# A change to a kernel

A Trainium2 kernel in Tile. Each change is traced through the code before it is run; then its result is given, and at the end why.

## The kernel

This version passes the check below.

~~~python
from contextlib import ExitStack
import numpy as np
import concourse.bass as bass
import concourse.tile as tile
from concourse import mybir
from concourse.masks import make_identity
from concourse._compat import with_exitstack
F32 = mybir.dt.float32
F32R = mybir.dt.float32r
U8 = mybir.dt.uint8
AF = mybir.ActivationFunctionType
ALU = mybir.AluOpType
AX = mybir.AxisListType
PSUM = bass.MemoryType.PSUM
P = 128
FMAX = float(np.finfo(np.float32).max)
@with_exitstack
def decoder_layer(
    ctx: ExitStack,
    tc: tile.TileContext,
    x: bass.AP,
    cx: bass.AP,
    qw: bass.AP,
    qs: bass.AP,
    kw: bass.AP,
    ks: bass.AP,
    vw: bass.AP,
    vs: bass.AP,
    ow: bass.AP,
    os_: bass.AP,
    wqd: bass.AP,
    wqk: bass.AP,
    wkvd: bass.AP,
    wvu: bass.AP,
    u1: bass.AP,
    v1: bass.AP,
    u2: bass.AP,
    v2: bass.AP,
    b1: bass.AP,
    b2: bass.AP,
    out: bass.AP,
):
    nc = tc.nc
    B, S, E = x.shape
    NT = B * S // P
    TB = S // P
    EC = E // P
    H, KVH, HD = 32, 8, 32
    KVD = KVH * HD
    XH, XD = 16, 64
    R = u1.shape[1]
    RC = R // P
    INTER = u2.shape[0]
    NF = (INTER + P - 1) // P
    FULL = INTER // P
    LAST = INTER - FULL * P
    xf = x.rearrange("b (t p) e -> (b t) p e", p=P)
    cf = cx.rearrange("b (t p) e -> (b t) p e", p=P)
    of = out.rearrange("b (t p) e -> (b t) p e", p=P)
    const = ctx.enter_context(tc.tile_pool(name="const", bufs=1, side="left"))
    stat = ctx.enter_context(tc.tile_pool(name="stat", bufs=1, side="left"))
    small = ctx.enter_context(tc.tile_pool(name="small", bufs=4, side="left"))
    dram = ctx.enter_context(tc.tile_pool(name="dram", bufs=1, space=bass.MemoryType.DRAM))
    wt = ctx.enter_context(tc.tile_pool(name="weights", bufs=1, side="right"))
    psA = ctx.enter_context(tc.tile_pool(name="psA", bufs=2, space=PSUM))
    psB = ctx.enter_context(tc.tile_pool(name="psB", bufs=1, space=PSUM))
    pss = ctx.enter_context(tc.tile_pool(name="pss", bufs=4, space=PSUM))
    pso = ctx.enter_context(tc.tile_pool(name="pso", bufs=1, space=PSUM))
    xin = ctx.enter_context(tc.tile_pool(name="x_in", bufs=4, side="left"))
    wk_ = ctx.enter_context(tc.tile_pool(name="work", bufs=1, side="left"))
    ident = const.tile([P, P], F32, name="ident")
    make_identity(nc, ident)
    ones = const.tile([P, P], F32, name="ones")
    nc.gpsimd.memset(ones, 1.0)
    mhalf = const.tile([P, TB], F32, name="mhalf")
    nc.gpsimd.memset(mhalf, -0.5)
    sel = const.tile([8, TB, P], F32, name="sel")
    nc.gpsimd.memset(sel, 1.0)
    for t in range(TB):
        nc.gpsimd.affine_select(
            sel[:, t, :], sel[:, t, :], [[1, P]], ALU.is_ge, 0.0,
            base=4 * t * 32, channel_multiplier=-32,
        )
        nc.gpsimd.affine_select(
            sel[:, t, :], sel[:, t, :], [[-1, P]], ALU.is_ge, 0.0,
            base=31 - 4 * t * 32, channel_multiplier=32,
        )
    x1 = dram.tile([NT, P, E], F32, name="x1")
    x2 = dram.tile([NT, P, E], F32, name="x2")
    dve, act = nc.vector.tensor_copy, nc.scalar.copy
    turn = [0]
    def bank(shape, name):
        turn[0] += 1
        if turn[0] % 3 == 1:
            return psB.tile(shape, F32, tag="psB", name=name)
        return psA.tile(shape, F32, tag="psA", name=name)
    def moments(mv, j, xs):
        st = small.tile([P, 2, 6], F32, tag="st", name="st")
        for h in range(2):
            nc.vector.bn_stats(st[:, h, :], xs[:, h * 512 : (h + 1) * 512])
        nc.vector.bn_aggr(mv[:, j, :], st.rearrange("p a b -> p (a b)"))
    def inv_std(rs, mv):
        nc.gpsimd.tensor_scalar_add(rs, mv[:, :, 1], 1e-5)
        nc.gpsimd.tensor_tensor(rs, rs, mhalf[:, : rs.shape[1]], ALU.pow)
    idle, credit = [], [0.0]
    def need(st):
        while not st.ready:
            idle.pop(0)()
    def statistics(st, mv, rs, tiles, first=False):
        st.ready = False
        def piece(j, h):
            if h == 0:
                st.six = small.tile([P, 2, 6], F32, tag="st", name="st")
            nc.vector.bn_stats(st.six[:, h, :], tiles[j][:, h * 512 : (h + 1) * 512])
            if h == 1:
                nc.vector.bn_aggr(mv[:, j, :], st.six.rearrange("p a b -> p (a b)"))
                if j == TB - 1:
                    inv_std(rs, mv)
                    st.ready = True
        pieces = [lambda j=j, h=h: piece(j, h) for j in range(TB) for h in range(2)]
        idle[:] = pieces + idle if first else idle + pieces
    mv2 = [stat.tile([P, TB, 2], F32, name=f"mv2_{b}") for b in range(B)]
    rs2 = [stat.tile([P, TB], F32, name=f"rs2_{b}") for b in range(B)]
    mv3 = [stat.tile([P, TB, 2], F32, name=f"mv3_{b}") for b in range(B)]
    rs3 = [stat.tile([P, TB], F32, name=f"rs3_{b}") for b in range(B)]
    def normed_half(x_, mv, rs, h):
        xn = wk_.tile([P, 512], F32, tag="xn", name="xn", bufs=2)
        nc.vector.tensor_scalar(
            xn, x_[:, h * 512 : (h + 1) * 512], mv, rs, ALU.subtract, ALU.mult
        )
        return xn
    def four_T(src, name):
        ps = bank([P, 4, P], name)
        for k in range(4):
            nc.tensor.transpose(ps[:, k, :], src[:, k * P : (k + 1) * P], ident)
        return ps
    class State:
        pass
    later, ripe = [], []
    def settle():
        now = list(ripe)
        ripe[:] = later
        later.clear()
        for f in now:
            f()
    class Part:
        def __init__(self, us, main, ahead=None):
            self.us, self.main, self.todo = us, main, ahead
        def ahead(self):
            if self.todo is not None:
                self.todo()
                self.todo = None
    queue = []
    def run_part():
        settle()
        p = queue.pop(0)
        p.ahead()
        if queue:
            queue[0].ahead()
        p.main()
        credit[0] += p.us
        while idle and credit[0] > 1.7:
            credit[0] -= 1.7
            idle.pop(0)()
        if not idle:
            credit[0] = 0.0
    qT_w = [wt.tile([P, EC, P], F32R, tag=f"qw{c}", name=f"qT_w{c}") for c in range(EC)]
    kT_w = wt.tile([P, EC, KVD], F32R, tag="kw", name="kT_w")
    vT_w = wt.tile([P, EC, KVD], F32R, tag="vw", name="vT_w")
    oT_w = wt.tile([P, EC, E], F32R, tag="ow", name="oT_w")
    v_sc = wt.tile([P, KVD], F32, tag="v_sc", name="v_sc")
    o_sc = wt.tile([P, E], F32, tag="o_sc", name="o_sc")
    def load_x(b):
        out = []
        for t in range(TB):
            xs = xin.tile([P, E], F32, tag="xin", name="xs")
            nc.sync.dma_start(xs, xf[b * TB + t])
            out.append(xs)
        return out
    xb, xr = {}, {}
    prow = wk_.tile([20, P], F32, tag="z", name="prow", bufs=2)
    for gh in range(2):
        nc.sync.dma_start(
            prow[gh * 4 : (gh + 1) * 4, :].rearrange("r (j d) -> r j d", d=HD),
            qs[gh * 512 : (gh + 1) * 512].rearrange("(j r d) -> r j d", j=4, r=4),
        )
    nc.sync.dma_start(prow[8:10, :], ks.rearrange("(c p) -> c p", p=P))
    nc.sync.dma_start(prow[10:12, :], vs.rearrange("(c p) -> c p", p=P))
    nc.sync.dma_start(prow[12:20, :], os_.rearrange("(c p) -> c p", p=P))
    pcol = wt.tile([P, 20], F32, name="pcol")
    ps = bank([P, 20], "ps_p")
    nc.tensor.transpose(ps, prow, ident[:20, :20])
    nc.vector.tensor_copy(pcol, ps)
    scol = wt.tile([P, 20], F32, name="scol")
    blocks = []
    def block(put, t, col, w, q=False, o=False):
        a = State()
        a.put, a.t, a.col, a.rows, a.q, a.o = put, t, col, w, q, o
        blocks.append(a)
    def columns(dst, t):
        return lambda e0: dst[:, e0 : e0 + 4, t * P : (t + 1) * P]
    for t in range(2):
        block(columns(kT_w, t), t, 8 + t, kw)
    for c in range(2):
        block(columns(qT_w[c], 0), c, c, qw, q=True)
    for t in range(2):
        block(columns(vT_w, t), t, 10 + t, vw)
    for c in range(2, EC):
        block(columns(qT_w[c], 0), c, c, qw, q=True)
    for t in range(EC):
        block(columns(oT_w, t), t, 12 + t, ow, o=True)
    room = ["oh1a", "oh1b", "ol1a", "ol1b", "oh0b", "ol0b", "oh0a", "ol0a"]
    where = room + room[:6] + room[:4] + room[:2]
    after = {}
    for i in range(len(room), len(where)):
        last = max(k for k in range(i) if where[k] == where[i])
        after.setdefault(last, []).append(i)
    def weight_load(i):
        a = blocks[i]
        a.w = wk_.tile([P, E], F32, tag=where[i], name="w")
        if a.q:
            gh, r = a.t // 4, a.t % 4
            for j in range(4):
                r0 = ((gh * 4 + j) * 4 + r) * HD
                nc.sync.dma_start(a.w[j * HD : (j + 1) * HD, :], a.rows[r0 : r0 + HD, :])
        elif a.o:
            rows = a.rows[a.t * P : (a.t + 1) * P, :]
            for c in range(EC):
                nc.sync.dma_start(
                    a.w[:, c * P : (c + 1) * P].rearrange("p (j d) -> p j d", d=HD),
                    rows.rearrange("p (g j r d) -> p g r j d", g=2, j=4, r=4)[:, c // 4, c % 4],
                )
        else:
            nc.sync.dma_start(a.w, a.rows[a.t * P : (a.t + 1) * P, :])
    def weight_sum(i):
        a = blocks[i]
        total = small.tile([P, 1], F32, tag="rs", name="total")
        nc.vector.tensor_reduce(total, a.w, AX.X, ALU.add, apply_absolute_value=True)
        s = small.tile([P, 1], F32, tag="s", name="s")
        nc.vector.tensor_scalar(s, total, 1.0 / E, 1e-8, ALU.mult, ALU.max)
        nc.gpsimd.tensor_scalar_mul(total, total, 0.0)
        nc.gpsimd.tensor_add(s, s, total)
        nc.gpsimd.tensor_mul(scol[:, a.col : a.col + 1], s, pcol[:, a.col : a.col + 1])
    def weight_turn(i):
        a = blocks[i]
        for h in range(2):
            nc.scalar.activation(
                a.put(4 * h), four_T(a.w[:, h * 512 : (h + 1) * 512], "ps_w"), AF.Sign
            )
    def weight_next(i):
        weight_turn(i)
        weight_sum(i)
        for k in after.get(i, []):
            weight_load(k)
    def scale_part(col0, n, dst):
        box = {}
        def ahead():
            box["dg"] = wk_.tile([P, n, P], F32, tag="xn", name="dg", bufs=2)
            for k in range(n):
                nc.gpsimd.tensor_scalar_mul(
                    box["dg"][:, k, :], ident, scol[:, col0 + k : col0 + k + 1]
                )
        def main():
            ps = bank([P, n, P], "ps_d")
            for k in range(n):
                nc.tensor.matmul(ps[:, k, :], ones, box["dg"][:, k, :], start=True, stop=True)
            nc.vector.tensor_copy(dst, ps.rearrange("p k c -> p (k c)"))
        return Part(0.3 * n, main, ahead)
    def weight(i):
        return Part(1.1, lambda: weight_next(i))
    def split(hi, lo, src):
        nc.scalar.copy(hi, src)
        nc.vector.tensor_sub(lo, src, hi)
    def nan_to_num(dst, y, shape, then):
        fin = wk_.tile(shape, U8, tag="fin", name="fin", bufs=2)
        tmp = wk_.tile(shape, F32, tag="z", name="tmp", bufs=2)
        nc.vector.tensor_scalar(dst, y, 0.0, 1e6, ALU.max, ALU.min)
        nc.gpsimd.tensor_scalar(tmp, y, 0.0, -1e6, ALU.min, ALU.max)
        nc.gpsimd.tensor_add(dst, dst, tmp)
        nc.vector.tensor_scalar(fin, y, 0.0, 0.0, ALU.mult, ALU.is_equal)
        def finish():
            nc.vector.copy_predicated(dst, fin, y)
            if then is not None:
                then()
        later.append(finish)
    def ln_parts(st, b):
        def ahead(q):
            t, h = q // 2, q % 2
            need(st)
            st.xn = getattr(st, "xn", {})
            st.xn[q] = normed_half(xb[b][t], st.mv[:, t, 0:1], st.rs[:, t : t + 1], h)
        def main(q):
            t, h = q // 2, q % 2
            if q == 0:
                st.xh = wk_.tile([P, EC, S], F32R, tag="xh", name="xh")
                st.xl = wk_.tile([P, EC, S], F32R, tag="xl", name="xl")
            ps = four_T(st.xn.pop(q), "ps_t")
            e4, t4 = slice(h * 4, (h + 1) * 4), slice(t * P, (t + 1) * P)
            split(st.xh[:, e4, t4], st.xl[:, e4, t4], ps)
        return [Part(0.5, lambda q=q: main(q), lambda q=q: ahead(q)) for q in range(2 * TB)]
    def ln_moments(st, b):
        st.mv = small.tile([P, TB, 2], F32, tag="mv1", name="mv1")
        st.rs = small.tile([P, TB], F32, tag="rs1", name="rs1")
        statistics(st, st.mv, st.rs, xb[b], first=True)
    def proj_T(st, w, col0, dst, then=None):
        box = {}
        def main(i):
            if i == 0:
                box["ps"] = bank([P, 2, S], "ps_q")
                box["y"] = wk_.tile([P, 2, S], F32, tag="y", name="y", bufs=2)
            ps, y = box["ps"], box["y"]
            for e in range(EC):
                for x_ in (st.xh, st.xl):
                    nc.tensor.matmul(
                        ps[:, i, :],
                        w(i, e),
                        x_[:, e, :],
                        start=(e == 0 and x_ is st.xh),
                        stop=(e == EC - 1 and x_ is st.xl),
                    )
            if i == 1:
                for k in range(2):
                    nc.scalar.activation(
                        y[:, k, :], ps[:, k, :], AF.Copy,
                        scale=scol[:, col0 + k : col0 + k + 1],
                    )
                nan_to_num(dst(), y, [P, 2, S], then)
        return [Part(2.0, lambda i=i: main(i)) for i in range(2)]
    def first_chunk(st, w, col, dst, scale=None):
        ps = bank([P, S], "ps_q1")
        for e in range(EC):
            for x_ in (st.xh, st.xl):
                nc.tensor.matmul(
                    ps, w(e), x_[:, e, :],
                    start=(e == 0 and x_ is st.xh),
                    stop=(e == EC - 1 and x_ is st.xl),
                )
        y = wk_.tile([P, S], F32, tag="y", name="y1", bufs=2)
        nc.scalar.activation(y, ps, AF.Copy, scale=scol[:, col : col + 1])
        fin = wk_.tile([P, S], U8, tag="fin", name="fin", bufs=2)
        tmp = wk_.tile([P, S], F32, tag="z", name="tmp", bufs=2)
        nc.vector.tensor_scalar(dst, y, 0.0, 1e6, ALU.max, ALU.min)
        nc.vector.tensor_scalar(tmp, y, 0.0, -1e6, ALU.min, ALU.max)
        nc.vector.tensor_scalar(fin, y, 0.0, 0.0, ALU.mult, ALU.is_equal)
        nc.vector.tensor_add(dst, dst, tmp)
        nc.vector.copy_predicated(dst, fin, y)
        if scale is not None:
            nc.vector.tensor_scalar_mul(dst, dst, scale)
    def q_parts(st, c0):
        return proj_T(
            st, lambda i, e: qT_w[c0 + i][:, e, :], c0, lambda: st.qT[:, c0 : c0 + 2, :]
        )
    K_SCALE = float(1.0 / np.sqrt(np.float32(HD)))
    def k_parts(st):
        def dst():
            st.kT = wk_.tile([P, 2, S], F32, tag="kT", name="kT", bufs=2)
            st.qT = wk_.tile([P, EC, S], F32, tag="qT", name="qT", bufs=2)
            return st.kT
        def then():
            nc.vector.tensor_scalar_mul(st.kT, st.kT, K_SCALE)
        return proj_T(st, lambda i, e: kT_w[:, e, i * P : (i + 1) * P], 8, dst, then)
    def v_parts(st):
        box = {}
        def main(t):
            if t == 0:
                box["ps"] = bank([P, TB, KVD], "ps_v")
                box["y"] = wk_.tile([P, TB, KVD], F32, tag="y", name="y", bufs=2)
            ps, y = box["ps"], box["y"]
            for e in range(EC):
                for x_ in (st.xh, st.xl):
                    nc.tensor.matmul(
                        ps[:, t, :],
                        x_[:, e, t * P : (t + 1) * P],
                        vT_w[:, e, :],
                        start=(e == 0 and x_ is st.xh),
                        stop=(e == EC - 1 and x_ is st.xl),
                    )
            if t == TB - 1:
                for k in range(TB):
                    nc.vector.tensor_mul(y[:, k, :], ps[:, k, :], v_sc)
                st.v = wk_.tile([P, TB, KVD], F32, tag="v", name="v", bufs=2)
                nan_to_num(st.v, y, [P, TB, KVD], None)
        return [Part(2.0, lambda t=t: main(t)) for t in range(TB)]
    def o_parts(st, t, h):
        b = st.b
        g = b * TB + t
        box = {}
        def main(half):
            if half == 0:
                box["ps"] = bank([P, 512], "ps_o")
            ps = box["ps"]
            for c in range(half * EC // 2, (half + 1) * EC // 2):
                for o_ in (st.oh, st.ol):
                    nc.tensor.matmul(
                        ps,
                        o_[c // 4][:, c % 4, t * P : (t + 1) * P],
                        oT_w[:, c, h * 512 : (h + 1) * 512],
                        start=(c == 0 and o_ is st.oh),
                        stop=(c == EC - 1 and o_ is st.ol),
                    )
            if half:
                y = wk_.tile([P, 512], F32, tag="y", name="y", bufs=2)
                nc.vector.tensor_mul(y, ps, o_sc[:, h * 512 : (h + 1) * 512])
                z = wk_.tile([P, 512], F32, tag="z", name="z", bufs=2)
                def then():
                    xs = xr[b][t][:, h * 512 : (h + 1) * 512]
                    nc.gpsimd.tensor_add(xs, xs, z)
                    if h == 1:
                        later.append(leave)
                def leave():
                    nc.gpsimd.dma_start(x1[g], xr[b][t])
                    if t == TB - 1:
                        statistics(xts[b], mv2[b], rs2[b], xr[b])
                nan_to_num(z, y, [P, 512], then)
        return [Part(2.0, lambda i=i: main(i)) for i in range(2)]
    def turned(p):
        ps = bank([P, TB, S], "ps_pt")
        for k in range(TB):
            for t in range(TB):
                nc.tensor.transpose(
                    ps[:, k, t * P : (t + 1) * P], p[:, t, k * P : (k + 1) * P], ident
                )
        pT = wk_.tile([P, TB, S], F32, tag="pT", name="pT", bufs=4)
        nc.scalar.copy(pT, ps)
        return pT
    class Self:
        def __init__(self, st, c):
            self.st, self.c = st, c
        def scores(self):
            st, c = self.st, self.c
            s = [pss.tile([P, TB, S], F32, tag="pss", name="s") for _ in range(4)]
            for t in range(TB):
                for j in range(4):
                    p0 = 32 * j
                    nc.tensor.matmul(
                        s[j][:, t, :],
                        st.qT[p0 : p0 + 32, c, t * P : (t + 1) * P],
                        st.kT[p0 : p0 + 32, c // 4, :],
                        start=True,
                        stop=True,
                    )
            return s
        def sums(self):
            self.po = pso.tile([P, 2, S], F32, tag="pso", name="po")
            nc.tensor.transpose(self.po[:8, 1, :P], self.sm.rearrange("p t j -> p (t j)"), ident)
            self.rT = wk_.tile([8, P], F32, tag="rT", name="rT")
            nc.vector.tensor_copy(self.rT, self.po[:8, 1, :P])
        def weighted(self, pTs):
            for k in range(TB):
                for j in range(4):
                    g, p0 = 4 * (self.c // 4) + j, 32 * j
                    nc.tensor.matmul(
                        self.po[p0 : p0 + 32, 0, :],
                        self.st.v[:, k, g * HD : (g + 1) * HD],
                        pTs[j][:, k, :],
                        start=(k == 0),
                        stop=(k == TB - 1),
                    )
        def early(self):
            for t in range(TB):
                nc.tensor.matmul(
                    self.po[:, 1, t * P : (t + 1) * P], sel[:, t, :], self.rT,
                    start=True, stop=True,
                )
            self.rb = wk_.tile([P, S], F32, tag="rb", name="rb")
            nc.scalar.copy(self.rb, self.po[:, 1, :])
        def late(self):
            st, c = self.st, self.c
            if c == 0:
                i = st.b % 2
                st.oh, st.ol = [
                    [wk_.tile([P, 4, S], F32R, tag=f"{n}{i}{h}", name=n) for h in "ab"]
                    for n in ("oh", "ol")
                ]
            nc.vector.tensor_mul(self.rb, self.po[:, 0, :], self.rb)
            split(st.oh[c // 4][:, c % 4, :], st.ol[c // 4][:, c % 4, :], self.rb)
    class Cross:
        def __init__(self, st, c):
            self.st, self.c = st, c
        def scores(self):
            st, c = self.st, self.c
            s = [pss.tile([P, TB, S], F32, tag="pss", name="s") for _ in range(4)]
            for i in range(2):
                for t in range(TB):
                    for j in range(2):
                        p0 = XD * j
                        nc.tensor.matmul(
                            s[2 * i + j][:, t, :],
                            st.cqk[p0 : p0 + XD, 2 * c + i, t * P : (t + 1) * P],
                            st.ckv[p0 : p0 + XD, :],
                            start=True,
                            stop=True,
                        )
            return s
        def sums(self):
            pass
        def weighted(self, pTs):
            self.po = pso.tile([P, 2, S], F32, tag="pso", name="po")
            for i in range(2):
                for k in range(TB):
                    for j in range(2):
                        nc.tensor.matmul(
                            self.po[XD * j : XD * (j + 1), i, :],
                            self.st.ckvT[:, k, :],
                            pTs[2 * i + j][:, k, :],
                            start=(k == 0),
                            stop=(k == TB - 1),
                        )
        def early(self):
            self.ol = wk_.tile([P, 2, S], F32, tag=("oh0a", "oh0b")[self.c % 2], name="ol")
            nc.vector.tensor_copy(self.ol, self.po)
        def late(self):
            ps = bank([P, TB, 4 * XD], "ps_o")
            for t in range(TB):
                for i in range(2):
                    nc.tensor.matmul(
                        ps[:, t, i * P : (i + 1) * P],
                        self.ol[:, i, t * P : (t + 1) * P],
                        xw.wvu[:, 2 * self.c + i, :],
                        start=True,
                        stop=True,
                    )
            y = wk_.tile([P, TB, 4 * XD], F32, tag="y", name="y", bufs=2)
            nc.vector.tensor_mul(
                y.rearrange("p t (h d) -> p (t h) d", h=4),
                ps.rearrange("p t (h d) -> p (t h) d", h=4),
                self.sm.rearrange("p t h -> p (t h)").unsqueeze(2).to_broadcast([P, 4 * TB, XD]),
            )
            for t in range(TB):
                xs = self.st.x[t][:, self.c * 4 * XD : (self.c + 1) * 4 * XD]
                nc.gpsimd.tensor_add(xs, xs, y[:, t, :])
    def step(cur, prev, parts, extra=None):
        s = cur.scores()
        nm = small.tile([P, 4, TB], F32, tag="nm", name="nm")
        cur.sm = small.tile([P, TB, 4], F32, tag="sm", name="sm")
        due = prev.prev if prev is not None else None
        if due is not None:
            due.early()
        pTs = []
        for j in range(4):
            nc.vector.tensor_reduce(nm[:, j, :], s[j], AX.X, ALU.max, negate=True)
            if prev is not None:
                pTs.append(turned(prev.p[j]))
        for p in queue[: min(parts, 2)]:
            p.ahead()
        if due is not None:
            due.late()
        cur.p, cur.prev = [], prev
        exps = []
        def exp(j, t):
            if t == 0:
                cur.p.append(wk_.tile([P, TB, S], F32, tag="p", name="p", bufs=4))
            nc.scalar.activation(
                cur.p[j][:, t, :], s[j][:, t, :], AF.Exp,
                bias=nm[:, j, t : t + 1], accum_out=cur.sm[:, t, j : j + 1],
            )
        exps = [(j, t) for j in range(4) for t in range(TB)]
        pe, sc = 0.0, 1.0
        for k in range(parts):
            pe += queue[0].us
            while exps and sc < pe:
                exp(*exps.pop(0))
                sc += 0.49
            run_part()
            if k == 0 and prev is not None:
                prev.sums()
            if k == 0 and extra is not None:
                extra()
        for e in exps:
            exp(*e)
        if not parts:
            if prev is not None:
                prev.sums()
            if extra is not None:
                extra()
        nc.vector.reciprocal(cur.sm, cur.sm)
        if prev is not None:
            prev.weighted(pTs)
            prev.prev = None
        return cur
    xw = State()
    xs_of = {}
    def cross_weights():
        w = wt.tile([P, 2, E], F32, tag="kw", name="w_down")
        xw.wqd = w[:, 0, :].rearrange("p (e l) -> p e l", e=EC)
        xw.wkvd = w[:, 1, :].rearrange("p (e a l) -> p e a l", e=EC, a=2)
        w = wt.tile([P, 2, E], F32, tag="vw", name="w_up")
        xw.wqk = w[:, 0, :]
        xw.wvu = w[:, 1, :].rearrange("p (i c) -> p i c", i=EC)
        nc.gpsimd.memset(w[:, 1, :], 0.0)
        nc.sync.dma_start(xw.wqd, wqd.rearrange("(e p) l -> p e l", p=P))
        nc.sync.dma_start(xw.wqk, wqk)
        for i in range(2):
            nc.sync.dma_start(xw.wkvd[:, :, i, :], wkvd.rearrange("(e p) l -> p e l", p=P))
        for j in range(2):
            nc.sync.dma_start(
                xw.wvu[XD * j : XD * (j + 1), :, XD * j : XD * (j + 1)],
                wvu.rearrange("l (i j d) -> l i j d", j=2, d=XD)[:, :, j, :],
            )
    def cross_x(st):
        st.x = []
        if st.b >= 3:
            need(fbs[(st.b - 3) // 2].half[(st.b - 3) % 2])
        for t in range(TB):
            xs = wt.tile([P, E], F32, tag=f"qw{2 * (st.b % 3) + t}", name="x1t")
            nc.sync.dma_start(xs, x1[st.b * TB + t])
            st.x.append(xs)
    def cross_c(st):
        st.c = []
        for t in range(TB):
            c = wt.tile([P, E], F32, tag=f"qw{6 + t}", name="c")
            nc.sync.dma_start(c, cf[st.b * TB + t])
            st.c.append(c)
    def ctx_parts(st, copies):
        def main(q):
            t, h = q // 2, q % 2
            if q == 0:
                st.cT = wk_.tile([P, EC, S], F32, tag="xh", name="cT")
            ps = four_T(st.c[t][:, h * 512 : (h + 1) * 512], "ps_c")
            copies[h](st.cT[:, h * 4 : (h + 1) * 4, t * P : (t + 1) * P], ps)
        return [Part(0.5, lambda q=q: main(q)) for q in range(2 * TB)]
    def ckv_part(st):
        def main():
            ps = bank([P, S], "ps_k")
            for e in range(EC):
                nc.tensor.matmul(
                    ps,
                    xw.wkvd[:, e].rearrange("p a l -> p (a l)"),
                    st.cT[:, e, :],
                    start=(e == 0),
                    stop=(e == EC - 1),
                )
            both = wk_.tile([P, 2, S], F32, tag="kT", name="ckv", bufs=2)
            st.ckv = both[:, 0, :]
            st.ckvT = both[:, 1, 0:P].rearrange("p (k l) -> p k l", k=TB)
            nc.vector.tensor_copy(st.ckv, ps)
        return [Part(3.5, main)]
    def ckvT_part(st):
        def main():
            ps = bank([P, TB, XD], "ps_kt")
            for k in range(TB):
                nc.tensor.transpose(
                    ps[:, k, :], st.ckv[0:XD, k * P : (k + 1) * P], ident[0:XD, 0:XD]
                )
            nc.vector.tensor_copy(st.ckvT, ps)
        return [Part(0.3, main)]
    def lnx_parts(st):
        def ahead(q):
            t, h = q // 2, q % 2
            need(st)
            st.xn = getattr(st, "xn", {})
            st.xn[q] = normed_half(st.x[t], mv2[st.b][:, t, 0:1], rs2[st.b][:, t : t + 1], h)
        def main(q):
            t, h = q // 2, q % 2
            if q == 0:
                st.xT = wk_.tile([P, EC, S], F32, tag="xl", name="xT")
            ps = four_T(st.xn.pop(q), "ps_t")
            dve(st.xT[:, h * 4 : (h + 1) * 4, t * P : (t + 1) * P], ps)
        return [Part(0.5, lambda q=q: main(q), lambda q=q: ahead(q)) for q in range(2 * TB)]
    def cq_part(st):
        def main():
            ps = bank([P, S], "ps_q")
            for e in range(EC):
                nc.tensor.matmul(
                    ps, xw.wqd[:, e, :], st.xT[:, e, :], start=(e == 0), stop=(e == EC - 1)
                )
            st.cq = wk_.tile([P, S], F32, tag="v", name="cq", bufs=2)
            nc.vector.tensor_scalar_mul(st.cq, ps, 1.0 / 8.0)
        return [Part(3.5, main)]
    def cqk_parts(st, copies):
        def main(i):
            if i == 0:
                st.cqk = wk_.tile([P, EC, S], F32, tag="qT", name="cqk", bufs=2)
            ps = bank([P, 2, S], "ps_qk")
            for k in range(2):
                c = 2 * i + k
                nc.tensor.matmul(
                    ps[:, k, :], xw.wqk[:, c * P : (c + 1) * P], st.cq, start=True, stop=True
                )
            copies[i % 2](st.cqk[:, 2 * i : 2 * i + 2, :], ps)
        return [Part(0.9, lambda i=i: main(i)) for i in range(EC // 2)]
    def x_leave(st):
        for t in range(TB):
            nc.gpsimd.dma_start(x2[st.b * TB + t], st.x[t])
        statistics(fbs[st.b // 2].half[st.b % 2], mv3[st.b], rs3[st.b], st.x)
    BT = 2 * TB
    W = BT * P
    NB = NT // BT
    fw = State()
    def v1_of(r, i, f, n):
        if r == 0:
            return fw.v1a[:, i * INTER + f * P : i * INTER + f * P + n]
        return fw.v1b[i][f // 8][:, (f % 8) * P : (f % 8) * P + n]
    def ffn_load_a():
        w = wt.tile([P, EC * E], F32, tag="ow", name="w_ffn")
        fw.v1a = w[:, 0 : 2 * INTER]
        fw.u1 = w[:, 2 * INTER : 2 * INTER + EC * R].rearrange("p (e r) -> p e r", e=EC)
        nc.sync.dma_start(fw.u1, u1.rearrange("(e p) r -> p e r", p=P))
        nc.sync.dma_start(fw.v1a, v1[0:P, :])
        fw.b2 = wt.tile([P, E], F32, tag="o_sc", name="b2_sb")
        nc.sync.dma_start(fw.b2, b2.partition_broadcast(P))
    def ffn_load_b():
        tags = ["oh1a", "oh1b", "ol1a", "ol1b", "ol0a", "ol0b"]
        fw.v1b = []
        for i in range(2):
            row = []
            for k in range(3):
                n = min(1024, INTER - k * 1024)
                w = wk_.tile([P, 1024], F32, tag=tags[i * 3 + k], name="v1b")
                c0 = i * INTER + k * 1024
                nc.sync.dma_start(w[:, 0:n], v1[P : 2 * P, c0 : c0 + n])
                row.append(w)
            fw.v1b.append(row)
    def ffn_bias_load():
        fw.b1_row = wk_.tile([2 * NF, P], F32, tag="rT", name="b1_row")
        nc.gpsimd.memset(fw.b1_row, 0.0)
        for i in range(2):
            nc.sync.dma_start(
                fw.b1_row[i * NF : i * NF + FULL, :],
                b1[i * INTER : i * INTER + FULL * P].rearrange("(c p) -> c p", p=P),
            )
            if LAST:
                nc.sync.dma_start(
                    fw.b1_row[i * NF + FULL : i * NF + FULL + 1, 0:LAST],
                    b1[i * INTER + FULL * P : (i + 1) * INTER].unsqueeze(0),
                )
    def ffn_bias():
        ps = bank([P, 2 * NF], "ps_b")
        nc.tensor.transpose(ps, fw.b1_row, ident[: 2 * NF, : 2 * NF])
        fw.b1 = wt.tile([P, 2 * NF], F32, tag="v_sc", name="b1_col")
        nc.vector.tensor_copy(fw.b1, ps)
    fw.u2 = []
    def u2_load(k, tile):
        w = tile.rearrange("p (f r) -> p f r", r=R)
        f0 = 4 * k
        n = min(4, FULL - f0)
        nc.sync.dma_start(
            w[:, 0:n, :], u2[f0 * P : (f0 + n) * P, :].rearrange("(f p) r -> p f r", p=P)
        )
        if LAST and f0 + n == FULL and n < 4:
            nc.sync.dma_start(w[0:LAST, n, :], u2[FULL * P : INTER, :])
        fw.u2.append(w)
    def ffn_load_u2():
        for k in range(4):
            u2_load(k, xin.tile([P, E], F32, tag="xin", name="u2_sb"))
    def ffn_load_end():
        for k in range(4, (NF + 3) // 4):
            u2_load(k, wk_.tile([P, E], F32, tag=("oh0a", "oh0b")[k - 4], name="u2_sb"))
    def ffn_load_v2():
        fw.v2 = wt.tile([P, RC, E], F32, tag="kw", name="v2_sb")
        for r in range(RC):
            nc.sync.dma_start(fw.v2[:, r, :], v2[r * P : (r + 1) * P, :])
    fbs = []
    for i in range(NB):
        fb = State()
        fb.i = i
        fb.half = [State(), State()]
        fbs.append(fb)
    def ffn_x(fb):
        while idle:
            idle.pop(0)()
        fb.x = []
        for j in range(BT):
            xs = wt.tile([P, E], F32, tag=f"qw{4 * ((fb.i + 1) % 2) + j}", name="x2t")
            nc.sync.dma_start(xs, x2[fb.i * BT + j])
            fb.x.append(xs)
    def head_parts(fb):
        def ahead(q):
            j, h = q // 2, q % 2
            b = fb.i * 2 + j // TB
            need(fb.half[j // TB])
            fb.xn = getattr(fb, "xn", {})
            fb.xn[q] = normed_half(
                fb.x[j], mv3[b][:, j % TB, 0:1], rs3[b][:, j % TB : j % TB + 1], h
            )
        def main(q):
            j, h = q // 2, q % 2
            if q == 0:
                fb.xT = [
                    wk_.tile([P, 4, W], F32, tag="qT", name="xT0", bufs=2),
                    wk_.tile([P, 4, W], F32, tag="xl", name="xT1"),
                ]
            ps = psA.tile([P, 4, P], F32, tag="psA", name="ps_t")
            xn = fb.xn.pop(q)
            for k in range(4):
                nc.tensor.transpose(ps[:, k, :], xn[:, k * P : (k + 1) * P], ident)
            (dve if h else act)(fb.xT[h][:, :, j * P : (j + 1) * P], ps)
        def factor(r):
            if r == 0:
                if fb.i % 2 == 0:
                    fb.pT = wk_.tile([P, RC, W], F32, tag="xh", name="pT")
                else:
                    fb.pT = fw.late[:, 0:RC, :]
            ps = psA.tile([P, W], F32, tag="psA", name="ps_p")
            for e in range(EC):
                nc.tensor.matmul(
                    ps,
                    fw.u1[:, e, r * P : (r + 1) * P],
                    fb.xT[e // 4][:, e % 4, :],
                    start=(e == 0),
                    stop=(e == EC - 1),
                )
            (dve if r else act)(fb.pT[:, r, :], ps)
        return [Part(0.5, lambda q=q: main(q), lambda q=q: ahead(q)) for q in range(2 * BT)] + [
            Part(7.0, lambda r=r: factor(r)) for r in range(RC)
        ]
    def hidden(fb, f):
        n = P if f < FULL else LAST
        hs = []
        for i in range(2):
            ps = pss.tile([P, W], F32, tag="pss", name="ps_h")
            for r in range(RC):
                nc.tensor.matmul(
                    ps[:n],
                    v1_of(r, i, f, n),
                    fb.pT[:, r, :],
                    start=(r == 0),
                    stop=(r == RC - 1),
                )
            hs.append(ps)
        bg = fw.b1[:n, f : f + 1]
        bu = fw.b1[:n, NF + f : NF + f + 1]
        sg = wk_.tile([P, W], F32, tag="p", name="sg", bufs=4)
        nc.scalar.activation(sg[:n], hs[0][:n], AF.Sigmoid, bias=bg)
        nc.vector.scalar_tensor_tensor(sg[:n], hs[0][:n], bg, sg[:n], ALU.add, ALU.mult)
        ac = wk_.tile([P, W], F32, tag="pT", name="ac", bufs=4)
        nc.vector.scalar_tensor_tensor(ac[:n], hs[1][:n], bu, sg[:n], ALU.add, ALU.mult)
        return ac, n
    def down(fb, f, ac, n):
        if f == 0:
            fb.zs = [
                pso.tile([P, W], F32, tag="pso", name="ps_z0"),
                psB.tile([P, W], F32, tag="psB", name="ps_z1"),
            ]
        for r in range(RC):
            nc.tensor.matmul(
                fb.zs[r],
                fw.u2[f // 4][:n, f % 4, r * P : (r + 1) * P],
                ac[:n],
                start=(f == 0),
                stop=(f == NF - 1),
            )
        if f == NF - 1:
            fb.zT = fw.late[:, RC : 2 * RC, :]
            for r, copy in enumerate((dve, act)):
                copy(fb.zT[:, r, :], fb.zs[r])
    def tail(fb, j):
        for h in range(E // 512):
            ps = psA.tile([P, 512], F32, tag="psA", name="ps_o")
            for r in range(RC):
                nc.tensor.matmul(
                    ps,
                    fb.zT[:, r, j * P : (j + 1) * P],
                    fw.v2[:, r, h * 512 : (h + 1) * 512],
                    start=(r == 0),
                    stop=(r == RC - 1),
                )
            y = wk_.tile([P, 512], F32, tag="y", name="y", bufs=2)
            nc.vector.tensor_add(y, ps, fw.b2[:, h * 512 : (h + 1) * 512])
            xs = fb.x[j][:, h * 512 : (h + 1) * 512]
            nc.gpsimd.tensor_add(xs, xs, y)
        nc.sync.dma_start(of[fb.i * BT + j], fb.x[j])
    sts, xts = [], []
    for b in range(B):
        for l in (sts, xts):
            st = State()
            st.b = b
            l.append(st)
    def mixed(a, b):
        out = []
        for i in range(max(len(a), len(b))):
            out += a[i : i + 1] + b[i : i + 1]
        return out
    def o_all(st):
        return [o_parts(st, t, h) for t in range(TB) for h in range(2)]
    def self_plan(b):
        st = sts[b]
        if b == 0:
            nxt = sts[1]
            v0 = v_parts(st)
            ln, k, v = ln_parts(nxt, 1), k_parts(nxt), v_parts(nxt)
            return [
                [weight(4), weight(5), v0[0], scale_part(10, 2, v_sc)]
                + [weight(6), v0[1], weight(7)],
                mixed(q_parts(st, 2) + q_parts(st, 4), [weight(8), weight(9), weight(10)]),
                mixed(q_parts(st, 6), [weight(11), weight(12)]),
                ln[:2] + [weight(13)] + ln[2:],
                mixed(k, [weight(14), weight(15)]),
                mixed(v, [weight(16), weight(17)]),
                mixed(q_parts(nxt, 0), [weight(18), scale_part(12, 4, o_sc[:, 0:512])])
                + [weight(19)],
                mixed(q_parts(nxt, 2), [scale_part(16, 4, o_sc[:, 512:1024])]),
            ]
        o = o_all(sts[b - 1])
        if b + 1 < B:
            nxt = sts[b + 1]
            ln = ln_parts(nxt, b + 1)
            return [
                q_parts(st, 4) + q_parts(st, 6),
                mixed(o[0], ln[:2]),
                mixed(o[1], ln[2:]),
                k_parts(nxt),
                o[2] + v_parts(nxt),
                o[3],
                q_parts(nxt, 0),
                q_parts(nxt, 2),
            ]
        x0 = xts[0]
        ln = lnx_parts(x0)
        return [
            q_parts(st, 4) + q_parts(st, 6),
            o[0],
            o[1],
            mixed(o[2], ln[:2]),
            mixed(o[3], ln[2:]),
            ctx_parts(x0, (dve, act)) + ckv_part(x0),
            cq_part(x0) + ckvT_part(x0),
            cqk_parts(x0, (dve, act)),
        ]
    o7 = []
    def cross_plan(b):
        if b + 1 == B:
            hp = head_parts(fbs[0])
            return [hp[0:4], hp[4:8], hp[8:9], hp[9:10]]
        x_ = xts[b + 1]
        o = o_all(sts[B - 1]) if b == 0 else o7
        o7[:] = o
        c, ln = ctx_parts(x_, (dve, act)), lnx_parts(x_)
        k, q, t, u = ckv_part(x_), cq_part(x_), ckvT_part(x_), cqk_parts(x_, (dve, act))
        if b == 0:
            return [c + k, mixed(o[0], ln[:2]), ln[2:] + q, t + u + o[1]]
        return [c + ln[:2], k + ln[2:], q + (o[b + 1] if b < 3 else []), t + u]
    def self_extra(b, c):
        if b == 0 and c == 1:
            return lambda: ln_moments(sts[1], 1)
        if b + 2 < B and c == EC - 1:
            return lambda: ln_moments(sts[b + 2], b + 2)
    def cross_extra(b, c):
        if c == 2 and b:
            return lambda: x_leave(xts[b - 1])
        if b == 4 and c == 1:
            return ffn_bias
    def self_loads(b, c):
        if c == 0 and b and b - 1 not in xr:
            xr[b - 1] = load_x(b - 1)
        if c == 4 and b + 2 < B:
            xb[b + 2] = load_x(b + 2)
        if b == B - 2 and c == 6:
            cross_weights()
        if b == B - 1:
            if c == 1:
                cross_x(xts[0])
                cross_c(xts[0])
            if c == 2:
                cross_x(xts[1])
                xr[b] = load_x(b)
    def cross_loads(b, c):
        if c == 1 and b + 2 < B:
            cross_c(xts[b + 2])
        if c == 3 and b + 2 < B:
            cross_x(xts[b + 2])
        if c == 0:
            if b == 0:
                cross_c(xts[1])
            if b == 2:
                ffn_load_a()
            if b == 3:
                ffn_load_b()
                ffn_bias_load()
            if b == 4:
                ffn_load_u2()
        if b == B - 2 and c == 3:
            ffn_x(fbs[0])
            ffn_load_v2()
    with tc.manual_schedule(
        engines={
            mybir.EngineType.PE,
            mybir.EngineType.DVE,
            mybir.EngineType.Activation,
            mybir.EngineType.Pool,
            mybir.EngineType.SP,
        }
    ):
        st = sts[0]
        xb[0] = load_x(0)
        for i in range(len(room)):
            weight_load(i)
        ln_moments(st, 0)
        need(st)
        weight_turn(0)
        st.xh = wk_.tile([P, EC, S], F32R, tag="xh", name="xh")
        st.xl = wk_.tile([P, EC, S], F32R, tag="xl", name="xl")
        lo = []
        for q in range(2 * TB):
            t, h = q // 2, q % 2
            xn = wk_.tile([P, 512], F32, tag="p", name="xn0", bufs=4)
            nc.vector.tensor_scalar(
                xn, xb[0][t][:, h * 512 : (h + 1) * 512],
                st.mv[:, t, 0:1], st.rs[:, t : t + 1], ALU.subtract, ALU.mult,
            )
            ps = pss.tile([P, 4, P], F32, tag="pss", name="ps_t")
            for k in range(4):
                nc.tensor.transpose(ps[:, k, :], xn[:, k * P : (k + 1) * P], ident)
            e4, t4 = slice(h * 4, (h + 1) * 4), slice(t * P, (t + 1) * P)
            nc.scalar.copy(st.xh[:, e4, t4], ps)
            lo.append((st.xl[:, e4, t4], ps, st.xh[:, e4, t4]))
        for a in lo:
            nc.vector.tensor_sub(*a)
        weight_turn(1)
        for i in range(2):
            weight_sum(i)
        for i in range(2):
            for k in after.get(i, []):
                weight_load(k)
        st.kT = wk_.tile([P, 2, S], F32, tag="kT", name="kT", bufs=2)
        st.qT = wk_.tile([P, EC, S], F32, tag="qT", name="qT", bufs=2)
        for i in range(2):
            first_chunk(
                st, lambda e: kT_w[:, e, i * P : (i + 1) * P], 8 + i, st.kT[:, i, :], K_SCALE
            )
            weight_next(2 + i)
        for i in range(2):
            first_chunk(st, lambda e: qT_w[i][:, e, :], i, st.qT[:, i, :])
        xb[1] = load_x(1)
        prev = None
        for kind, sts_, plan, loads, extra, n in (
            (Self, sts, self_plan, self_loads, self_extra, EC),
            (Cross, xts, cross_plan, cross_loads, cross_extra, XH // 4),
        ):
            for b in range(B):
                ps_ = plan(b)
                for p in ps_:
                    queue.extend(p)
                for c in range(n):
                    loads(b, c)
                    prev = step(kind(sts_[b], c), prev, len(ps_[c]), extra(b, c))
        pairs = [(fb, f) for fb in fbs for f in range(NF)]
        acs = {}
        def hidden_next(n):
            acs[n] = hidden(*pairs[n])
        prev.prev.early()
        pTs = [turned(p) for p in prev.p]
        prev.prev.late()
        fw.late = None
        hidden_next(0)
        prev.weighted(pTs)
        hidden_next(1)
        prev.early()
        prev.late()
        ffn_load_end()
        fw.late = wt.tile([P, 2 * RC, W], F32, tag="vw", name="late")
        settle()
        settle()
        lag = 2
        for n in range(2, len(pairs) + lag):
            fb, f = pairs[n] if n < len(pairs) else (None, n)
            if fb is not None:
                hidden_next(n)
                if fb.i == 0 and f == 3:
                    x_leave(xts[B - 1])
                elif idle:
                    idle.pop(0)()
                if fb.i + 1 < NB:
                    if f == 6:
                        ffn_x(fbs[fb.i + 1])
                    if f == 8:
                        hp = head_parts(fbs[fb.i + 1])
                        queue.extend(hp)
                        queue[0].ahead()
                    if 9 <= f < 9 + len(hp):
                        run_part()
            m = n - lag
            down(*pairs[m], *acs.pop(m))
            if fb is not None and fb.i and 2 <= f < 2 + BT:
                tail(fbs[fb.i - 1], f - 2)
        for j in range(BT):
            tail(fbs[NB - 1], j)
_INS = [
    "x", "ctx_4096",
    "L0_attn_q_weight", "L0_attn_q_scale", "L0_attn_k_weight", "L0_attn_k_scale",
    "L0_attn_v_weight", "L0_attn_v_scale", "L0_attn_o_weight", "L0_attn_o_scale",
    "L0_xattn_Wq_d", "L0_xattn_W_qk", "L0_xattn_Wkv_d", "L0_xattn_Wv_u",
    "L0_ffn_U1", "L0_ffn_V1", "L0_ffn_U2", "L0_ffn_V2", "L0_ffn_b1", "L0_ffn_b2",
]
_OUTS = [((8, 256, 1024), "float32")]
def kernel(**inputs):
    import numpy as _np
    import concourse.bacc as _bacc
    import concourse.tile as _tile
    from concourse import mybir as _mybir
    from concourse.bass_utils import run_bass_kernel_spmd as _run
    nc = _bacc.Bacc("TRN2", target_bir_lowering=False, num_devices=1)
    arrays, args = {}, []
    for name in _INS:
        a = _np.ascontiguousarray(inputs[name])
        arrays[f"in_{name}_dram"] = a
        args.append(nc.dram_tensor(f"in_{name}_dram", a.shape, _mybir.dt.from_np(a.dtype), kind="ExternalInput").ap())
    for i, (shape, dtype) in enumerate(_OUTS):
        dt = _mybir.dt.from_np(_np.dtype(dtype))
        args.append(nc.dram_tensor(f"out_{i}_dram", shape, dt, kind="ExternalOutput").ap())
    with _tile.TileContext(nc) as tc:
        decoder_layer(tc, *args)
    r = _run(nc, [arrays], core_ids=[0])
    got = tuple(r.results[0][f"out_{i}_dram"] for i in range(len(_OUTS)))
    return got[0]
~~~

## The check

Each version is built for the chip and then run in the instruction-level simulator with its race detector on. The run must end, and the outputs must be finite and agree with the reference within bounds. A version can fail by a data race, a semaphore race, a deadlock, NaN or inf, wrong values, a read of memory that it has not written, or a refusal by the build. The simulator fills memory that was never written with NaN and refuses most reads of bytes that still belong to an earlier tile. Tile gives a tile its slot at its first write; tiles of one tag take their slots in the order in which the code first writes them, while other ready work may be reordered; a deadlock over slots is found when the kernel is built.

## Change 1, to the kernel above

~~~diff
--- before.py
+++ after.py
@@ -621,26 +621,32 @@
         return [Part(0.5, lambda q=q: main(q)) for q in range(2 * TB)]
     def ckv_part(st):
         def main():
-            ps = bank([P, S], "ps_k")
+            ps = bank([P, P], "ps_k")
             for e in range(EC):
-                nc.tensor.matmul(
-                    ps,
-                    xw.wkvd[:, e].rearrange("p a l -> p (a l)"),
-                    st.cT[:, e, :],
-                    start=(e == 0),
-                    stop=(e == EC - 1),
-                )
+                for t in range(TB):
+                    nc.tensor.matmul(
+                        ps[XD * t : XD * (t + 1), :],
+                        xw.wkvd[:, e, t, :],
+                        st.cT[:, e, t * P : (t + 1) * P],
+                        start=(e == 0),
+                        stop=(e == EC - 1),
+                    )
             both = wk_.tile([P, 2, S], F32, tag="kT", name="ckv", bufs=2)
             st.ckv = both[:, 0, :]
             st.ckvT = both[:, 1, 0:P].rearrange("p (k l) -> p k l", k=TB)
-            nc.vector.tensor_copy(st.ckv, ps)
-        return [Part(3.5, main)]
+            for t in range(TB):
+                here, there = slice(XD * t, XD * (t + 1)), slice(XD * (1 - t), XD * (2 - t))
+                cols = slice(t * P, (t + 1) * P)
+                nc.vector.tensor_copy(st.ckv[here, cols], ps[here, :])
+                nc.sync.dma_start(st.ckv[there, cols], st.ckv[here, cols])
+        return [Part(1.8, main)]
     def ckvT_part(st):
         def main():
             ps = bank([P, TB, XD], "ps_kt")
             for k in range(TB):
+                here = slice(XD * k, XD * (k + 1))
                 nc.tensor.transpose(
-                    ps[:, k, :], st.ckv[0:XD, k * P : (k + 1) * P], ident[0:XD, 0:XD]
+                    ps[:, k, :], st.ckv[here, k * P : (k + 1) * P], ident[here, here]
                 )
             nc.vector.tensor_copy(st.ckvT, ps)
         return [Part(0.3, main)]
@@ -687,6 +693,7 @@
     W = BT * P
     NB = NT // BT
     fw = State()
+    COPIES = 2 if 2 * LAST == P else (1 if LAST else 0)
     def v1_of(r, i, f, n):
         if r == 0:
             return fw.v1a[:, i * INTER + f * P : i * INTER + f * P + n]
@@ -719,9 +726,9 @@
                 fw.b1_row[i * NF : i * NF + FULL, :],
                 b1[i * INTER : i * INTER + FULL * P].rearrange("(c p) -> c p", p=P),
             )
-            if LAST:
+            for h in range(COPIES):
                 nc.sync.dma_start(
-                    fw.b1_row[i * NF + FULL : i * NF + FULL + 1, 0:LAST],
+                    fw.b1_row[i * NF + FULL : i * NF + FULL + 1, h * LAST : (h + 1) * LAST],
                     b1[i * INTER + FULL * P : (i + 1) * INTER].unsqueeze(0),
                 )
     def ffn_bias():
@@ -737,8 +744,11 @@
         nc.sync.dma_start(
             w[:, 0:n, :], u2[f0 * P : (f0 + n) * P, :].rearrange("(f p) r -> p f r", p=P)
         )
-        if LAST and f0 + n == FULL and n < 4:
-            nc.sync.dma_start(w[0:LAST, n, :], u2[FULL * P : INTER, :])
+        if f0 + n == FULL and n < 4:
+            for h in range(COPIES):
+                nc.sync.dma_start(
+                    w[h * LAST : (h + 1) * LAST, n, :], u2[FULL * P : INTER, :]
+                )
         fw.u2.append(w)
     def ffn_load_u2():
         for k in range(4):
@@ -806,25 +816,29 @@
         ]
     def hidden(fb, f):
         n = P if f < FULL else LAST
+        halves = COPIES if f == FULL else 1
+        w_ = W // halves
         hs = []
         for i in range(2):
-            ps = pss.tile([P, W], F32, tag="pss", name="ps_h")
+            ps = pss.tile([P, w_], F32, tag="pss", name="ps_h")
             for r in range(RC):
-                nc.tensor.matmul(
-                    ps[:n],
-                    v1_of(r, i, f, n),
-                    fb.pT[:, r, :],
-                    start=(r == 0),
-                    stop=(r == RC - 1),
-                )
+                for h in range(halves):
+                    nc.tensor.matmul(
+                        ps[h * n : h * n + n],
+                        v1_of(r, i, f, n),
+                        fb.pT[:, r, h * w_ : (h + 1) * w_],
+                        start=(r == 0),
+                        stop=(r == RC - 1),
+                    )
             hs.append(ps)
-        bg = fw.b1[:n, f : f + 1]
-        bu = fw.b1[:n, NF + f : NF + f + 1]
-        sg = wk_.tile([P, W], F32, tag="p", name="sg", bufs=4)
-        nc.scalar.activation(sg[:n], hs[0][:n], AF.Sigmoid, bias=bg)
-        nc.vector.scalar_tensor_tensor(sg[:n], hs[0][:n], bg, sg[:n], ALU.add, ALU.mult)
-        ac = wk_.tile([P, W], F32, tag="pT", name="ac", bufs=4)
-        nc.vector.scalar_tensor_tensor(ac[:n], hs[1][:n], bu, sg[:n], ALU.add, ALU.mult)
+        m = n * halves
+        bg = fw.b1[:m, f : f + 1]
+        bu = fw.b1[:m, NF + f : NF + f + 1]
+        sg = wk_.tile([P, w_], F32, tag="p", name="sg", bufs=4)
+        nc.scalar.activation(sg[:m], hs[0][:m], AF.Sigmoid, bias=bg)
+        nc.vector.scalar_tensor_tensor(sg[:m], hs[0][:m], bg, sg[:m], ALU.add, ALU.mult)
+        ac = wk_.tile([P, w_], F32, tag="pT", name="ac", bufs=4)
+        nc.vector.scalar_tensor_tensor(ac[:m], hs[1][:m], bu, sg[:m], ALU.add, ALU.mult)
         return ac, n
     def down(fb, f, ac, n):
         if f == 0:
@@ -832,14 +846,18 @@
                 pso.tile([P, W], F32, tag="pso", name="ps_z0"),
                 psB.tile([P, W], F32, tag="psB", name="ps_z1"),
             ]
-        for r in range(RC):
-            nc.tensor.matmul(
-                fb.zs[r],
-                fw.u2[f // 4][:n, f % 4, r * P : (r + 1) * P],
-                ac[:n],
-                start=(f == 0),
-                stop=(f == NF - 1),
-            )
+        halves = COPIES if f == FULL else 1
+        w_ = W // halves
+        for k in range(RC):
+            for h in range(halves):
+                r = (k + h) % RC
+                nc.tensor.matmul(
+                    fb.zs[r][:, h * w_ : (h + 1) * w_],
+                    fw.u2[f // 4][h * n : h * n + n, f % 4, r * P : (r + 1) * P],
+                    ac[h * n : h * n + n],
+                    start=(f == 0),
+                    stop=(f == NF - 1),
+                )
         if f == NF - 1:
             fb.zT = fw.late[:, RC : 2 * RC, :]
             for r, copy in enumerate((dve, act)):
~~~

### Trace

1. The hunks, in the diff's order.
- `ckv_part`: `ps` becomes `[P, P]`. Each e has one matmul per t into partitions 64t..64t+63. Two VectorE copies and two sync DMAs fill `st.ckv` (tag `kT`).
- `ckvT_part`: transpose k reads `st.ckv` and `ident` at partitions 64k..64k+63 and writes `ps[:, k, :]` of one `ps_kt` tile.
- `COPIES`: a new constant.
- `ffn_bias_load`: the last bias row of `b1_row` is loaded `COPIES` times along its columns.
- `u2_load`: the last `u2` chunk is loaded `COPIES` times along partitions.
- `hidden`: at `f == FULL` the tokens split over two partition halves. The `pss`, `p` and `pT` tiles narrow to `w_`.
- `down`: at `f == FULL` there are four matmuls over `h` and `r = (k + h) % RC` into `fb.zs` (`pso`, `psB`).

2. Constants. S=256, TB=2, EC=8, XD=64, W=512, and RC=2 from the two `zs` tiles. INTER is an input shape and is not printed.
- `range(3)` in `ffn_load_b` gives INTER > 2048.
- `w_ffn` holds 2·INTER + 8·256 ≤ 8192, so INTER ≤ 3072.
- With LAST=64 (INTER=2752 fits: FULL=21, NF=22), COPIES=2. With any other LAST, COPIES ≤ 1 and the FFN hunks reduce to the old code.
- The FFN steps take COPIES=2. The ckv hunks do not depend on it.

3. `ckv_part` matmuls. Do two open groups in one bank clear each other's bits?
- At e=0, t=0 has `start=True` on partitions 0..63, and t=1 has `start=True` on 64..127.
- The Trainium skill, "PSUM — Partial Sum Buffer", says the first matmul of a group clears bits only in the quadrants it writes. Here these are quadrants 0-1 and 2-3, so the groups are independent.
- Trips e=4 and e=7 add into their own halves.
- Both operands span 128 rows, so these are column tiles, which may share a bank.
- `xw.wkvd[:, e, t, :]` is [128, 64], and `cross_weights` loads the same `wkvd` for both i. Half t therefore holds the latent of tokens 128t..128t+127, as intended.

4. Filling `st.ckv`.
- t=0: the copy writes `[0:64, 0:128]`, and the DMA copies it to `[64:128, 0:128]`.
- t=1: the copy writes `[64:128, 128:256]`, and the DMA copies it to `[0:64, 128:256]`.
- All four blocks are written, and `Cross.scores` reads `st.ckv[p0 : p0 + XD, :]` for p0 = 0 and 64, so both halves are complete copies.
- Each DMA is SBUF to SBUF, float32 on both sides, with disjoint source and destination. Tile draws the semaphore waits from copy to DMA and from DMA to scores.
- Can the sync queue close a cycle? The t=0 DMA waits on a VectorE copy that is earlier in program order. Loads queued before it on sync, such as `cross_c(xts[b + 2])`, wait on readers that were also issued earlier. Every wait points backwards in program order, so no cycle forms.

5. `ckvT_part` values.
- k=0 reads `st.ckv[0:64, 0:128]` with `ident[0:64, 0:64]`.
- k=1 reads `st.ckv[64:128, 128:256]` with `ident[64:128, 64:128]`, which is again a 64×64 identity.
- Both sources are the blocks that VectorE wrote. The operands of each transpose start on the same partition, 0 or 64, which is a legal tile row. The numbers are right.

6. `ckvT_part` bank. Do the two transposes collide?
- `ps = bank([P, TB, XD], "ps_kt")` is 2·64·4 = 512 bytes per partition, which is one bank.
- k=0 writes bytes 0..255 and k=1 writes bytes 256..511. Both write partitions 0..127, so all four quadrants of the same bank.
- Before the change both transposes read rows 0..63, a single row tile. Now k=0 is row tile 0 and k=1 is row tile 64.
- The Trainium skill, "TensorE: Matmul & The Clock Gate", describes a transpose as a matmul. It says matmuls on distinct row groups run concurrently, starting a few nanoseconds apart. They start and end in program order, but their writes overlap in time.
- The Trainium skill, "PSUM — Partial Sum Buffer", says different row tiles must not access one bank at the same time and that software has to separate them. A collision was measured at 4 or more fp32 columns, and these writes have 64.
- The loop `for k in range(TB)` issues the two transposes back to back. Tile gives two TensorE instructions queue order only.
- The data waits do not separate them. k=1 waits for the t=1 copy in `ckv_part`, and k=0 waits for the t=0 copy. In `self_plan(B - 1)`, `cq_part(x0)` with 8 matmuls sits between `ckv_part` and `ckvT_part`. Nothing makes k=1 wait for k=0 to complete.
- By contrast, `Cross.scores` sends row tiles j=0 and j=1 to different tiles, `s[2 * i + j]`.
- The two writes into `ps_kt` are an unordered same-bank pair from different row tiles, first issued for `xts[0]` and again for every batch.

7. Bias and `u2` loads.
- Row `i * NF + FULL` of `b1_row` gets columns 0..63 and 64..127. After the transpose, `fw.b1[:128, 21]` holds the bias twice. The DMAs follow the memset and are disjoint.
- `u2_load(5)` has f0=20 and n=min(4, 1)=1, so f0+n=21=FULL. `w[0:64, 1, :]` and `w[64:128, 1, :]` are both written, and these are what `fw.u2[5][h*64 : h*64+64, 1, ...]` reads.

8. `hidden` at f=21. Here n=64, halves=2, w_=256, m=128.
- For r=0, h=0 starts on partitions 0..63 with tokens 0..255, and h=1 starts on 64..127 with tokens 256..511.
- r=1 accumulates into both. These are different quadrants with full 128-row operands, so the bits stay separate.
- `sg[:128]` and `ac[:128]` are fully written, and all SBUF inputs start at partition 0.
- For f=0 and f=10, halves=1 and the code equals the old form.

9. `down` at f=21. The issue order is:
- (k0,h0) → `zs[0][:, 0:256]`, rows 0..63
- (k0,h1) → `zs[1][:, 256:512]`, rows 64..127
- (k1,h0) → `zs[1][:, 0:256]`, rows 0..63
- (k1,h1) → `zs[0][:, 256:512]`, rows 64..127

Every (r, h) pair occurs once. `start` is false, and the bits were set over all 512 columns from f=0, so by the bits alone each of the four would add on the chip. The rotation separates the pair within one k. However, the second and third matmuls are neighbours on TensorE, use different row tiles, and both write `zs[1]`, a single `psB` bank, on all 128 partitions. With COPIES=2 this is a second conflict of the same kind, met later.

10. Space and plan. The narrowed tiles are smaller than their tags' maxima, so nothing grows. `Part(1.8, ...)` only shifts where `exp` calls and `idle` pieces are placed, and `need` still guards the statistics.

11. Weighing. Values, coverage and space close in steps 3-5, 7, 8 and 10. The first fault met is step 6, two row tiles writing the one bank of `ps_kt` with no wait between them, which is present whatever INTER is. The `zs[1]` pair of step 9 ranks second. The build could refuse such a pair, but the Trainium skill leaves this separation to software. The forecast is a PSUM bank conflict reported by the race detector at the first `ckvT_part`.

Verdict before the run: it fails with a data race (chance of passing: 14 in 100).

### Result

The version failed with a data race.

~~~text
PsumBankConflict: PSUM bank conflict (core 0): PE WRITE(ps_kt_9126) and the earlier PE WRITE(ps_kt_9126) both use PSUM bank 2, partitions 0-31, and nothing orders them: the earlier instruction is PE instruction #4508 and engine PE is only synchronized with PE instructions through #4494. PSUM collision: two Tensor Engine matmuls from different row tiles (stationary operands at SBUF partitions 0 and 64, tiling mode 64x128) write the same PSUM bank quadrant (partitions 0-127 and 0-127) without ordering. The PE array runs different row tiles of one tiling mode concurrently; on trn2 this is NRT error 1004 (PSUM_COLLISION) at 4 or more fp32 columns per matmul and silently wrong sums at 1-2 columns.
Prior Instruction I-9127 :  PE Matmult wait:S[Activation_49]>=1018 out=[dt.float32@ps_kt_9126_set:[[128, 128], [1, 64]]] in=[dt.float32@ident_87_set:[[128, 64], [1, 64]], dt.float32@ckv_9026_set:[[512, 64], [1, 128]]] start_tensor_calc=True stop_tensor_calc=True is_transpose=True tile_size=(64, 128) tile_position=(0, 0) 
Current Instruction I-9128 :  PE Matmult out=[dt.float32@ps_kt_9126_set+64:[[128, 128], [1, 64]]] in=[dt.float32@ident_87_set+8256:[[128, 64], [1, 64]], dt.float32@ckv_9026_set+32896:[[512, 64], [1, 128]]] start_tensor_calc=True stop_tensor_calc=True is_transpose=True tile_size=(64, 128) tile_position=(64, 0)  update:S[PE_49]+=2
~~~

## Trying a fix

Step 6 found this fault: I-9127 and I-9128 are the k=0 and k=1 transposes, from row tiles 0 and 64 into bank 2 of ps_kt_9126. Here each row tile gets its own bank. Step 9's zs pairs repeat the slip, so row tile 64 gets a separate bank there too.

~~~diff
--- before.py
+++ after.py
@@ -643,11 +643,12 @@
     def ckvT_part(st):
         def main():
-            ps = bank([P, TB, XD], "ps_kt")
+            pk = [bank([P, XD], "ps_kt") for _ in range(TB)]
             for k in range(TB):
                 here = slice(XD * k, XD * (k + 1))
                 nc.tensor.transpose(
-                    ps[:, k, :], st.ckv[here, k * P : (k + 1) * P], ident[here, here]
-                )
-            nc.vector.tensor_copy(st.ckvT, ps)
+                    pk[k], st.ckv[here, k * P : (k + 1) * P], ident[here, here]
+                )
+            for k in range(TB):
+                nc.vector.tensor_copy(st.ckvT[:, k, :], pk[k])
         return [Part(0.3, main)]
     def lnx_parts(st):
@@ -849,12 +850,13 @@
         halves = COPIES if f == FULL else 1
         w_ = W // halves
-        for k in range(RC):
+        if halves == 2:
+            fb.zh = pss.tile([P, RC, w_], F32, tag="pss", name="ps_zh")
+        for r in range(RC):
             for h in range(halves):
-                r = (k + h) % RC
                 nc.tensor.matmul(
-                    fb.zs[r][:, h * w_ : (h + 1) * w_],
+                    fb.zh[:, r, :] if h else fb.zs[r][:, 0:w_],
                     fw.u2[f // 4][h * n : h * n + n, f % 4, r * P : (r + 1) * P],
                     ac[h * n : h * n + n],
-                    start=(f == 0),
+                    start=(f == 0 or h == 1),
                     stop=(f == NF - 1),
                 )
@@ -863,4 +865,8 @@
             for r, copy in enumerate((dve, act)):
                 copy(fb.zT[:, r, :], fb.zs[r])
+            if halves == 2:
+                for r in range(RC):
+                    right = fb.zT[:, r, w_:W]
+                    nc.vector.tensor_add(right, right, fb.zh[:, r, :])
     def tail(fb, j):
         for h in range(E // 512):
~~~

The two bank calls give each transpose a tile of its own, so the transposes no longer share one tile's bank. In down, row tile 0 writes only zs and row tile 64 only zh, a 2048-byte pss tile; tensor_add joins them with one PSUM input. New risks are the shifted bank rotation, one more pss tile per block, and reading the right halves of zs without a stop there. No held tile blocks its own reader, so a pass is likely. Chance of passing: 84 in 100.

The patched version passed the check.

The run confirms that separate banks end the reported conflict; the patched version was not run on a chip. The patch cures the fault and keeps the row tiles. It costs a second bank and a second copy in `ckvT_part`, and adds a `pss` tile and two `tensor_add` calls per block in `down`. Those `down` hunks were not tested alone, and they act only with `COPIES` 2, which rests on an unprinted INTER.

## Why change 1 failed

The deciding rule comes from the Trainium skill, "PSUM — Partial Sum Buffer": different row tiles must not access one bank at the same time, and software has to separate them. Queue order does not do that.

In the original kernel one `ps_kt` tile was safe because both transposes read rows `0:XD`, a single row tile.

A chip would be harmed too: with 64 fp32 columns per write, the skill page gives error 1004 when the writes overlap.

The trace in hindsight. Step 6 decided it, and the run of change 1 bears it out. Steps 2 and 7 to 9 rested on a guessed INTER=2752, a shape that is not printed. The doubt in step 11 is settled: the build accepted the pair and the race detector reported it. The `zs[1]` pair of step 9 was not reached in the failing run, as the check stopped earlier. With `COPIES` 2, (k0,h0) and (k1,h1) form a like pair in `zs[0]`, which step 9 does not name as a conflict. In the patched version row tile 64 writes `fb.zh` and row tile 0 writes `fb.zs`, so both pairs are gone.

To carry over. When a change moves the operands of a matmul or transpose to another start partition, list the TensorE writes before and after it, not only the adjacent ones, and check that no two of one tiling mode from different row tiles land in the same PSUM bank and quadrant with only queue order between them.
